# A change to a kernel

A Trainium2 kernel in Tile. Each change is traced through the code before it is run; then its result is given, and at the end why.

## The inputs

From the reference program:

~~~python
kernel_name = 'mk_seq_preln_d2_jaxref_r4_2d83eb'
~~~

The reference program's inputs, by name, type and shape:

~~~text
L0_attn_x: float32 [2, 1024, 512]
L0_attn_Wq: float32 [16, 512, 32]
L0_attn_bq: float32 [16, 32]
L0_attn_Wk: float32 [16, 512, 32]
L0_attn_bk: float32 [16, 32]
L0_attn_Wv: float32 [16, 512, 32]
L0_attn_bv: float32 [16, 32]
L0_attn_Wo: float32 [512, 512]
L0_attn_bo: float32 [512]
L0_ffn_gate_w: float32 [32, 512]
L0_ffn_w_gate_proj: float32 [32, 192, 512]
L0_ffn_w_up_proj: float32 [32, 192, 512]
L0_ffn_w_down_proj: float32 [32, 512, 192]
L1_attn_w_in: float32 [2048, 512]
L1_attn_w_param: float32 [2064, 512]
L1_attn_w_out: float32 [512, 1024]
L1_ffn_lut: float32 [16]
L1_ffn_gate_idx: int32 [1376, 512]
L1_ffn_up_idx: int32 [1376, 512]
L1_ffn_down_idx: int32 [512, 1376]
~~~

## The kernel

This version passes the check below. Parts that the changes do not touch are left out, as marked.

~~~python
from contextlib import ExitStack
from itertools import chain, islice
import concourse.bass as bass
import concourse.tile as tile
from concourse import mybir
from concourse._compat import with_exitstack
F32 = mybir.dt.float32
I32 = mybir.dt.int32
U32 = mybir.dt.uint32
BF16 = mybir.dt.bfloat16
AF = mybir.ActivationFunctionType
ALU = mybir.AluOpType
AX = mybir.AxisListType
PSUM = bass.MemoryType.PSUM
DRAM = bass.MemoryType.DRAM
P = 128
B, T, D = 2, 1024, 512
NT = B * T
NBLK = NT // P
NCC = D // P
LN_EPS = 1e-5
F32_MIN = -3.4028234663852886e38
H, DH = 16, 32
NG = H // 4
TBLK = T // P
E, I, TOPK = 32, 192, 8
NPAIR = E // 2
NHC = 2 * I // P
TT = 512
NTT = NT // TT
CAPB = 5
CAP = CAPB * P
FRONTB = 2
BACK = CAP - FRONTB * P
ROW = D + 1 + E
SH, SD, CT = 16, 64, 8
NHP = SH // 2
NCH = 8
ST = 128
NST = T // ST
NSEQ = ST // 64
SCH = ST // CT
FI, NLUT = 1376, 16
NFC = (FI + P - 1) // P
FTAIL = FI - (NFC - 1) * P
def _moments(nc, g, x_sb, blk, mv):
    stats = g["small"].tile([P, 6], F32, tag="ln_st", name="ln_st")
    nc.vector.bn_stats(stats, x_sb[:, blk, :])
    nc.vector.bn_aggr(mv, stats)
def _norms(nc, g, x_sb, blocks):
    n = len(blocks)
    mv = g["small"].tile([P, n, 2], F32, tag="ln_mv", name="ln_mv")
    for i, blk in enumerate(blocks):
        _moments(nc, g, x_sb, blk, mv[:, i, :])
    rstd = g["small"].tile([P, n], F32, tag="ln_rs", name="ln_rs")
    nc.scalar.activation(rstd, mv[:, :, 1], AF.Sqrt, bias=g["eps"])
    return mv, rstd
def _normed(nc, x_sb, i, blk, norms, pool, row):
    mv, rstd = norms
    xn = pool.tile([P, row[1]], F32, tag=row[0], name="ln_xn")[:, :D]
    nc.vector.tensor_scalar(
        xn, x_sb[:, blk, :], mv[:, i, 0:1], rstd[:, i : i + 1], ALU.subtract, ALU.mult
    )
    return xn
def _turn(nc, g, xn, blk, xnT, psum, tag):
    pt = psum.tile([P, NCC, P], F32, tag=tag, name="ln_pt")
    for cc in range(NCC):
        nc.tensor.transpose(pt[:, cc, :], xn[:, cc * P : (cc + 1) * P], g["ident"])
    nc.scalar.copy(xnT[:, :, blk * P : (blk + 1) * P], pt)
def _layer_norm(nc, g, x_sb, blocks, xnT, pool, psum, tag):
    norms = _norms(nc, g, x_sb, blocks)
    nc.vector.reciprocal(norms[1], norms[1])
    for i, blk in enumerate(blocks):
        xn = _normed(nc, x_sb, i, blk, norms, pool, ("ln_xn", D))
        _turn(nc, g, xn, blk, xnT, psum, tag)
class _Router:
    def __init__(self, tc, g, x_sb, a, pool, rows, acc, left, ready):
# ... lines 78 to 81 left out
        self.earlier = self.mask = None
        self.over = pool.tile([P, 1], I32, tag="over", name="over")
        self.wr = pool.tile([P, NCC, E], F32, tag="wr", name="wr")
        nc.scalar.dma_start(out=self.wr, in_=a["wr"])
        self.ones = pool.tile([P, P], F32, tag="ones", name="ones")
        nc.gpsimd.memset(self.ones, 1.0)
        self.before = pool.tile([P, P], F32, tag="before", name="before")
# ... lines 89 to 92 left out
        self.number = pool.tile([P, NBLK], I32, tag="number", name="number")
        nc.gpsimd.iota(self.number, pattern=[[P, NBLK]], base=0, channel_multiplier=1)
        self.spare = pool.tile([P, NBLK, TOPK], I32, tag="spare", name="spare")
# ... lines 96 to 99 left out
        self.first = pool.tile([P, E], I32, tag="first", name="first")
        nc.gpsimd.iota(self.first, pattern=[[CAP, E]], base=1, channel_multiplier=0)
        self.last = pool.tile([P, E], I32, tag="last", name="last")
        nc.gpsimd.iota(self.last, pattern=[[CAP, E]], base=CAP, channel_multiplier=0)
        self.room = pool.tile([P, E], F32, tag="room", name="room")
    def count(self, more):
        s = self.pool.tile([P, E], F32, tag="earlier", name="earlier", bufs=3)
        if self.earlier is None:
            self.tc.nc.vector.tensor_copy(s, more)
        else:
            self.tc.nc.vector.tensor_tensor(s, self.earlier, more, ALU.add)
        self.earlier = s
    def total(self, bank):
        total = bank("p", [P, E])
        self.tc.nc.tensor.matmul(total, lhsT=self.ones, rhs=self.earlier, start=True, stop=True)
        return total
    def second(self, bank):
        nc = self.tc.nc
        nc.vector.tensor_scalar(
            self.room, self.total(bank), -1.0, float(CAP), ALU.mult, ALU.add
        )
        nc.vector.tensor_scalar(self.room, self.room, float(BACK), None, ALU.min)
        self.earlier = None
    def route(self, blocks, wk, row_of, bank, apart=False):
# ... lines 124 to 128 left out
        mv = g["small"].tile([P, n, 2], F32, tag="ln_mv", name="ln_mv")
# ... lines 130 to 137 left out
        rstd = g["small"].tile([P, n], F32, tag="ln_rs", name="ln_rs")
# ... lines 139 to 142 left out
        logits = wk.tile([P, n, E], F32, tag="logits", name="logits")
# ... lines 144 to 153 left out
        for row in xr:
# ... lines 155 to 157 left out
            xT.append(wk.tile([P, NCC, P], F32, tag="rt_xT", name="rt_xT", bufs=n))
# ... lines 159 to 168 left out
        top = wk.tile([P, n, TOPK], F32, tag="top", name="top")
        left = wk.tile([P, n, E], F32, tag="left", name="left")
# ... lines 171 to 176 left out
        chosen = wk.tile([P, n, E], F32, tag="chosen", name="chosen")
# ... lines 178 to 190 left out
        valid = wk.tile([P, n, E], F32, tag="valid", name="valid")
        key = wk.tile([P, n, E], F32, tag="key", name="key")
        def each(t):
            return t.unsqueeze(1).to_broadcast([P, n, E])
# ... lines 195 to 202 left out
        slot = wk.tile([P, n, TOPK], F32, tag="slot", name="slot")
        for i in range(n):
            nc.vector.max(slot[:, i, :], key[:, i, :])
        idx = self.pool.tile([P, n, TOPK], U32, tag="idx", name="idx", bufs=3)
        none = wk.tile([P, n, TOPK], F32, tag="none", name="none")
# ... lines 208 to 211 left out
        ex = wk.tile([P, n, E], F32, tag="ex", name="ex")
# ... lines 213 to 218 left out
        den = wk.tile([P, n], F32, tag="den", name="den")
# ... lines 220 to 227 left out
        miss = wk.tile([P, n, E], F32, tag="miss", name="miss")
# ... lines 229 to 253 left out
    def finish(self, bank):
        nc = self.tc.nc
        more = self.pool.tile([P, E], F32, tag="more", name="more")
        nc.vector.tensor_tensor(more, self.total(bank), self.room, ALU.subtract)
        most = self.pool.tile([P, 1], F32, tag="most", name="most")
        nc.vector.tensor_reduce(most, more, AX.X, ALU.max)
        nc.vector.tensor_scalar(self.over, most, 0.0, None, ALU.is_gt)
def _after(tc, later, earlier, kind=mybir.DependencyClass.Sync):
    tc.add_manual_dep(
        later.ins, earlier.ins.name, mybir.DependencyInfo(kind, mybir.DependencyReason.DATA)
    )
def _attention(tc, g, x_sb, a, router, gates, load_gates, make_experts):
    nc = tc.nc
    rows, acc, ready = router.rows, router.acc, router.ready
    with ExitStack() as ctx:
        wp = ctx.enter_context(tc.tile_pool(name="at_w", bufs=1, side="right"))
        ps_f = ctx.enter_context(tc.tile_pool(name="at_ps_f", bufs=2, space=PSUM))
        dr = ctx.enter_context(tc.tile_pool(name="at_dr", bufs=2, space=DRAM))
        inner = ctx.enter_context(ExitStack())
        kv = inner.enter_context(tc.tile_pool(name="at_kv", bufs=1))
        wk = inner.enter_context(tc.tile_pool(name="at_wk", bufs=2))
        pp = inner.enter_context(tc.tile_pool(name="at_p", bufs=1))
        rp = inner.enter_context(tc.tile_pool(name="at_row", bufs=4))
        ps_s = inner.enter_context(tc.tile_pool(name="at_ps_s", bufs=4, space=PSUM))
        ps_y = inner.enter_context(tc.tile_pool(name="at_ps_y", bufs=2, space=PSUM))
        def load_x(blocks):
            for blk in blocks:
                nc.sync.dma_start(
                    out=x_sb[:, blk, :], in_=a["x"][blk * P : (blk + 1) * P, :]
                )
        w = {}
        def load_w(n, tag):
            w[n] = wp.tile([P, NCC, D], F32, tag=tag, name=n)
            nc.sync.dma_start(out=w[n], in_=a[n])
        def load_qk(n):
            w[n] = (
                gates.tile([P, NCC, 2 * I], F32, tag="wgu", name=n, bufs=2),
                wp.tile([P, NCC, P], F32, tag=n, name=n),
            )
            for t, c in zip(w[n], (0, 2 * I)):
                nc.sync.dma_start(out=t, in_=a[n][:, :, c : c + t.shape[2]])
# ... lines 295 to 300 left out
        cmask = wp.tile([P, P], F32, tag="cmask", name="cmask")
        nc.scalar.dma_start(out=cmask, in_=a["consts"][:, 3, :])
        bqk = wp.tile([P, 2, NG], F32, tag="bqk", name="bqk")
        nc.scalar.dma_start(out=bqk, in_=a["bqk"])
        bqs = wp.tile([P, NG], F32, tag="bqs", name="bqs")
        bvo = wp.tile([P, 2, D], F32, tag="bvo", name="bvo")
        for i in range(2):
            nc.scalar.dma_start(out=bvo[:, i, :], in_=a["bvo"][i].partition_broadcast(P))
        blank = rp.tile([P, ROW], F32, tag="row", name="blank")
        nc.gpsimd.memset(blank, 0.0)
        nob = wp.tile([P, 1], I32, tag="nob", name="nob")
        nc.gpsimd.iota(nob, pattern=[[0, 1]], base=NT, channel_multiplier=1)
        nc.gpsimd.tensor_copy(blank[:, D : D + 1], nob)
        def clear():
            for n in range(E * CAPB):
                yield rows[1 + n * P : 1 + (n + 1) * P, :], blank
            for n in range(NBLK + 1):
                yield acc[1][n * P : (n + 1) * P, :], blank[:, :D]
            yield acc[0][NT : NT + P, :], blank[:, :D]
        clearing = clear()
        def clear_some(n, after):
            for dst, src in islice(clearing, n):
                t = nc.sync.dma_start(out=dst, in_=src)
                _after(tc, t, after)
                if src is blank:
                    ready.append(t)
        qa = [kv.tile([P, 2, T], F32, tag=f"qa{i}", name=f"qa{i}") for i in range(2)]
        ka = [kv.tile([P, 2, T], F32, tag=f"ka{i}", name=f"ka{i}") for i in range(2)]
        nm = kv.tile([P, 4, P], F32, tag="nm", name="nm")
        xnT = kv.tile([P, NCC, T], F32, tag="xnT", name="xnT")
        v = kv.tile([P, TBLK, H // 2, 3, DH], F32, tag="v", name="v")
# ... lines 332 to 354 left out
        def output_bias(b):
            for blk in range(b * TBLK, (b + 1) * TBLK):
                tc.keep_in_program_order(
                    nc.gpsimd.tensor_tensor(
                        x_sb[:, blk, :], x_sb[:, blk, :], bvo[:, 1, :], ALU.add
                    )
                )
                yield
        def project_v(b):
            for sb in range(TBLK):
                pv = ps_f.tile([P, D], F32, tag="f", name="pv")
# ... lines 366 to 380 left out
        def project_qk(i):
# ... lines 382 to 385 left out
            for hf in range(2):
                tok = slice(hf * 512, (hf + 1) * 512)
                for s, (dst, wn) in enumerate(((q, "wq"), (k, "wk"))):
                    pq = ps_f.tile([P, 512], F32, tag="f", name="pq")
# ... lines 390 to 428 left out
        def maxima(i, psum, tag):
            q, k = qa[i % 2], ka[i % 2]
            mx = mxs[i] = g["small"].tile(
# ... lines 432 to 435 left out
            for unit in units:
                sp = [psum.tile([P, 512], F32, tag=tag, name="sp") for _ in range(2)]
# ... lines 438 to 452 left out
                for hh in range(2):
                    for (tb, pr, k0, k1), (c0, c1) in zip(unit, at):
                        m = mx[:, tb, pr, hh]
                        if k1 == tb + 1:
                            c1 -= P
                            junk = wk.tile([P, P], F32, tag="junk", name="junk", bufs=1)
# ... lines 459 to 469 left out
        def fold(i, hf):
# ... lines 471 to 478 left out
            pt = ps_s.tile([P, 4, P], F32, tag="s", name="nm_ps")
# ... lines 480 to 490 left out
        def finish(i, qt, y):
            gi = i % NG
            sums = dr.tile([4, 512], F32, tag="sums", name="sums")
            inv = dr.tile([4, 512], F32, tag="inv", name="inv")
            raw = wk.tile([P, 2, 512], F32, tag="raw", name="raw", bufs=1)
# ... lines 496 to 500 left out
            sm = g["small"].tile([P, 16], F32, tag="sm", name="sm", bufs=2)
# ... lines 502 to 505 left out
            rb = wk.tile([P, 2, 512], F32, tag="rb", name="rb", bufs=1)
# ... lines 507 to 518 left out
        def scores(i, qt, kb):
# ... lines 520 to 522 left out
            for j in range(4):
                half = slice((j % 2) * 64, (j % 2) * 64 + 64)
                st = ps_s.tile([P, 512], F32, tag="s", name="st")
# ... lines 526 to 534 left out
                if n < TBLK:
                    pT = router.pool.tile([P, ROW], F32, tag=f"row{n}", name="pT")[:, :512]
                else:
                    pT = pp.tile([P, 512], F32, tag=f"p{n}", name="pT")
# ... lines 539 to 565 left out
        def project_out(b, y):
            for tb in range(TBLK):
                po = ps_f.tile([P, D], F32, tag="f", name="po")
                for cc in range(NCC):
                    nc.tensor.matmul(
                        po, lhsT=y[:, cc, tb * P : (tb + 1) * P], rhs=w["wo"][:, cc, :],
                        start=cc == 0, stop=cc == NCC - 1,
                    )
                blk = b * TBLK + tb
                nc.vector.tensor_tensor(x_sb[:, blk, :], x_sb[:, blk, :], po, ALU.add)
                yield
        def run(steps):
            for _ in steps:
                pass
        def route_first():
            ready, sent = [], []
            def bank(tag, shape):
                return ps_f.tile(shape, F32, tag="f", name="rt_" + tag)
            def row_of(blk):
                return rp.tile([P, ROW], F32, tag="row", name="row")
            def routing():
                for blk in range(0, TBLK, 2):
                    while blk > 2 * len(sent) + 2:
                        yield
                    routed = yield from router.route([blk, blk + 1], wk, row_of, bank)
                    ready.append(router.send(routed, range(TOPK)))
                    yield
            def sending():
                for _ in range(TBLK // 2):
                    while not ready:
                        yield
                    yield from ready.pop(0)
                    sent.append(True)
            return routing(), sending()
        def route_last(y):
            experts = make_experts()
            psum = ctx.enter_context(tc.tile_pool(name="rt_ps", bufs=1, space=PSUM))
            router.mask = None
            experts.banks = {"g": (psum, "g", 3), "t": (psum, "t", 2), "o": (ps_f, "f", 2)}
            def bank(tag, shape):
                if tag == "t":
                    return psum.tile(shape, F32, tag="t", name="rt_t", bufs=2)
                return psum.tile(shape, F32, tag="p", name="rt_" + tag)
            def row_of(blk):
                return router.pool.tile(
                    [P, ROW], F32, tag=f"row{blk % TBLK}", name="row"
                )
# ... lines 613 to 616 left out
            for i, blocks in enumerate(parts):
                sk = ctx.enter_context(tc.tile_pool(name=f"rt_wk{i}", bufs=1))
                routes.append(router.route(blocks, sk, row_of, bank, apart=True))
            routed = {}
            def go(r, n=1):
                for _ in range(n):
                    done = advance(routes[r])
                    if done:
                        routed[r] = done[0]
                        run(router.send(routed[r], range(places[r])))
# ... lines 627 to 646 left out
        def advance(routing):
            try:
                next(routing)
            except StopIteration as end:
                return [end.value] if end.value else []
            return []
        def first_groups():
            run(normalise(0))
            nc.vector.tensor_scalar(bqs, bqk[:, 0, :], DH**-0.5, None, ALU.mult)
            run(project_qk(0))
            other = chain(project_v(0), project_qk(1))
            for u, _ in enumerate(maxima(0, ps_s, "s")):
                if u % 3:
                    next(other)
            run(fold(0, 0))
            run(fold(0, 1))
            load_w("wo", "wvo")
        def group(i, beside, sending):
            b, gi = divmod(i, NG)
            if gi == 0:
                yT[0] = wp.tile([P, NG, T], F32, tag="yT", name="yT")
# ... lines 668 to 672 left out
            def one(n):
                nonlocal y
                qt, kb = blocks[n]
                if kb == 0:
                    y = [ps_y.tile([P, 512], F32, tag="y", name="y") for _ in range(2)]
                values(i, qt, kb, made[n], y)
# ... lines 679 to 751 left out
def _look_up(tc, g, a, pool, lut, ffn_w):
    nc = tc.nc
    half = FI // 2
    pieces = []
    for src, dst in (("gidx", "wg"), ("uidx", "wu")):
        for cc in range(NCC):
            for hf in range(2):
                cols = slice(hf * half, (hf + 1) * half)
                pieces.append((P, half, a[src][:, cc, cols], ffn_w[dst][:, cc, cols]))
    for fc in range(NFC - 1):
        pieces.append((P, D, a["didx"][:, fc, :], ffn_w["wd"][:, fc, :]))
    pieces.append((FTAIL, D, a["didx_tail"], ffn_w["wd_tail"]))
    def load(n, width, src, dst):
        idx = pool.tile([P, half], I32, tag="idx", name="idx", bufs=2)[:n, :width]
        nc.sync.dma_start(out=idx, in_=src)
        return idx
    def shorten(idx, n, width, src, dst):
        short = pool.tile([P, half], BF16, tag="short", name="short", bufs=2)[:n, :width]
        nc.scalar.copy(short, idx)
        return short
    idx = load(*pieces[0])
    yield
    short = shorten(idx, *pieces[0])
    for i, (n, width, src, dst) in enumerate(pieces):
        more = pieces[i + 1 : i + 2]
        acc = pool.tile([P, half], F32, tag="acc", name="acc", bufs=2)[:n, :width]
        for k in range(NLUT):
# ... lines 779 to 782 left out
            else:
                hit = pool.tile([P, half], BF16, tag="hit", name="hit", bufs=2)[:n, :width]
# ... lines 785 to 797 left out
def _expert_gates(tc, a, loaded):
    nc = tc.nc
    HB = P // 2
    def load(e, pool, bufs):
        wgu = pool.tile([P, NCC, 2 * I], F32, tag="wgu", name="wgu", bufs=bufs)
        m, t = ((0, P), (HB, 0))[e % 2]
        for s, n in enumerate(("wg", "wu")):
            src = a[n][e // 2]
# ... lines 806 to 809 left out
            nc.sync.dma_start(
                out=wgu[:, :, 2 * P + s * HB : 2 * P + (s + 1) * HB],
                in_=src[:, :, c + t : c + t + HB],
            )
        loaded[e] = wgu
    return load
class _Experts:
    def __init__(self, tc, g, a, router, pools, gates, load_gates, loaded):
# ... lines 818 to 821 left out
        self.banks = {}
        order = [(0, 0), (1, 0), (2, 0), (0, 1), (1, 1)]
        for n in range(3, E):
            order += [(n, 0), (n - 1, 1)]
        self.order = order + [(E - 1, 1)]
        self.xg, self.wds, self.turned, self.made = {}, {}, {}, {}
        self.turn = 0
        self.both = False
    def bank(self, kind, shape, name):
        pool, tag, bufs = self.banks[kind]
        return pool.tile(shape, F32, tag=tag, name=name, bufs=bufs)
    def expert(self, p):
        return E - 1 - self.order[p][0]
    def blocks(self, p):
        return (FRONTB, CAPB - FRONTB)[self.order[p][1]]
    def load_rows(self, p):
        if p >= len(self.order):
            return
        tc, e, n = self.tc, self.expert(p), self.blocks(p)
        back = self.order[p][1]
        xg = self.wk.tile([P, CAPB - FRONTB, ROW], F32, tag="xg", name="xg", bufs=3)[:, :n]
        needed = [
            s for sent in self.router.sent[: 1 + back] for s in chain(*sent[: E - e])
        ]
        r = 1 + e * CAP + back * FRONTB * P
        got = tc.nc.sync.dma_start(
            out=xg,
            in_=self.router.rows[r : r + n * P, :].rearrange("(n p) d -> p n d", p=P),
        )
        for s in needed:
            _after(tc, got, s)
        tc.declare_no_dep(
            got.ins, group="sent", keep=[s.ins for s in needed],
            reason="the others bring no row of this part",
        )
        tc.add_to_no_dep_group("read", got.ins)
        self.xg[p] = xg
    def load_weights(self, n):
# ... lines 860 to 864 left out
        HB = P // 2
        nc = self.tc.nc
        wd = self.wds[n] = self.dw.tile([P, 2, D], F32, tag="wd", name="wd", bufs=4)
        src = self.a["wd"][e // 2]
        nc.sync.dma_start(out=wd[:, 0, :], in_=src[:, e % 2 * 2, :])
        tail = src[e % 2 * HB : (e % 2 + 1) * HB, 1, :]
        for r in (0, HB):
            nc.sync.dma_start(out=wd[r : r + HB, 1, :], in_=tail)
    def begin_turn(self, p):
        if p >= len(self.order):
            return
        nc, n, xg = self.tc.nc, self.blocks(p), self.xg[p]
        most = CAPB - FRONTB
        xgT = self.wk.tile([P, NCC, most * P], F32, tag="xgT", name="xgT", bufs=2)
        tok = self.wk.tile([P, most], U32, tag="tok", name="tok", bufs=4)[:, :n]
        rw = self.wk.tile([P, most], F32, tag="rw", name="rw", bufs=4)[:, :n]
        nc.vector.tensor_copy(rw, xg[:, :, D + 1 + self.expert(p)])
        nc.vector.tensor_copy(tok, xg[:, :, D])
        self.turned[p] = xgT, tok, rw
    def turn_block(self, p, j):
        if p >= len(self.order) or j >= self.blocks(p):
            return
        nc, xg, xgT = self.tc.nc, self.xg[p], self.turned[p][0]
        pt = self.bank("t", [P, NCC, P], "xg_ps")
        for cc in range(NCC):
            nc.tensor.transpose(pt[:, cc, :], xg[:, j, cc * P : (cc + 1) * P], self.g["ident"])
        nc.scalar.copy(xgT[:, :, j * P : (j + 1) * P], pt)
    def gates(self, p, m):
        nc = self.tc.nc
        HB = P // 2
        cols = self.blocks(p) * P
        xgT, wgu = self.turned[p][0], self.loaded[self.expert(p)]
        pg = self.bank("g", [P, (CAPB - FRONTB) * P], "pg")[:, :cols]
        for cc in range(NCC):
            nc.tensor.matmul(
                pg, lhsT=wgu[:, cc, m * P : (m + 1) * P], rhs=xgT[:, cc, :cols],
                start=cc == 0, stop=cc == NCC - 1,
            )
        most = (CAPB - FRONTB) * P
        if m == 0:
            hT = self.wk.tile([P, most], F32, tag="hT", name="hT", bufs=2)
            hU = self.wk.tile([P, FRONTB * P], F32, tag="hU", name="hU", bufs=2)
            s = self.wk.tile([P, most], F32, tag="s", name="s", bufs=3)
            self.made[p] = hT, hU, s
            nc.scalar.activation(s[:, :cols], pg, AF.Silu)
        elif m == 1:
            hT, hU, s = self.made[p]
            nc.vector.tensor_tensor(hT[:, :cols], s[:, :cols], pg, ALU.mult)
        else:
            hU = self.made[p][1]
            s = self.wk.tile([P, most], F32, tag="s", name="s", bufs=3)
            nc.scalar.activation(s[HB:, :cols], pg[:HB], AF.Silu)
            low = cols - P
            for r, c0, c1 in ((0, 0, low), (HB, low, cols)):
                nc.vector.tensor_tensor(
                    hU[r : r + HB, : c1 - c0], s[HB:, c0:c1], pg[HB:, c0:c1], ALU.mult
                )
    def down(self, p, part):
        if p < 0:
            return
        nc = self.tc.nc
        HB = P // 2
        n = self.blocks(p)
        pairs = ((0, n - 1),) + tuple((j,) for j in range(1, n - 1))
        if part >= len(pairs):
            return
        hT, hU, _ = self.made[p]
        wd, (_, tok, rw) = self.wds[self.order[p][0]], self.turned[p]
        pair = pairs[part]
        po = [self.bank("o", [P, D], "yo") for _ in pair]
        for o, j in zip(po, pair):
            nc.tensor.matmul(
                o, lhsT=hT[:, j * P : (j + 1) * P], rhs=wd[:, 0, :], start=True, stop=False
            )
        for o, j in zip(po, pair):
            r, c = (HB, 0) if j == n - 1 else (0, j * P)
            nc.tensor.matmul(
                o, lhsT=hU[r : r + HB, c : c + P], rhs=wd[r : r + HB, 1, :],
                start=False, stop=True,
            )
        for o, j in zip(po, pair):
            y = self.wk.tile([P, D], F32, tag="y", name="y", bufs=6)
            nc.scalar.activation(y, o, AF.Copy, scale=rw[:, j : j + 1])
            to = self.turn % 2 if self.both else 1
            nc.gpsimd.indirect_dma_start(
                out=self.router.acc[to][:, :],
                out_offset=bass.IndirectOffsetOnAxis(ap=tok[:, j : j + 1], axis=0),
                in_=y, in_offset=None, compute_op=ALU.add,
            )
            self.turn += 1
    def part(self, p):
        back = self.order[p - 1] if p else (0, 0)
        if back[1]:
            self.load_weights(back[0] + 3)
# ... lines 959 to 963 left out
        self.down(p - 1, 0)
# ... lines 965 to 968 left out
        self.down(p - 1, 1)
# ... lines 970 to 972 left out
    def ahead(self):
# ... lines 974 to 983 left out
        for p in range(2):
            back = self.order[p]
            self.gates(p, 0)
            self.begin_turn(p + 1)
# ... lines 988 to 990 left out
            self.down(p - 1, 0)
# ... lines 992 to 996 left out
    def rest(self, sends, fetch):
        tc, a = self.tc, self.a
        nc = tc.nc
        with ExitStack() as ctx:
            def pool(name, bufs, space=None):
                kw = {} if space is None else {"space": space}
                return ctx.enter_context(
                    tc.tile_pool(name=name, bufs=bufs, reuse_waits="tile", **kw)
                )
            self.banks = {
                "g": (pool("se_ps_g", 4, PSUM), "g", 4),
                "t": (pool("se_ps_t", 2, PSUM), "t", 2),
                "o": (pool("se_ps_o", 2, PSUM), "o", 2),
            }
            lk = pool("se_lk", 1)
            self.both = True
            def send(k):
                for routed, places in sends:
                    if places == [k]:
                        for _ in self.router.send(routed, places):
                            pass
# ... lines 1018 to 1021 left out
            lut = lk.tile([P, NLUT], F32, tag="lut", name="lut")
            nc.scalar.dma_start(out=lut, in_=a["lut"][0].partition_broadcast(P))
            look_up = _look_up(tc, self.g, a, lk, lut, self.ffn_w)
            next(look_up)
            for p in range(2, len(self.order)):
                n, back = self.order[p]
                if p == 2:
                    send(2)
                elif not back and n < TOPK:
                    send(n)
                for i, _ in enumerate(self.part(p)):
                    for _ in range(1 + back + (i == 0)):
                        next(look_up, None)
                if back and n >= TOPK:
                    next(fetch, None)
            for i in range(2):
                self.down(len(self.order) - 1, i)
            for _ in chain(look_up, fetch):
                pass
def _left_over(tc, g, x_sb, a, left, acc):
    nc = tc.nc
    with ExitStack() as ctx:
        wp = ctx.enter_context(tc.tile_pool(name="ex_w", bufs=1))
        wk = ctx.enter_context(tc.tile_pool(name="ex_wk", bufs=1))
        ps_g = ctx.enter_context(tc.tile_pool(name="ex_ps_g", bufs=3, space=PSUM))
        ps_u = ctx.enter_context(tc.tile_pool(name="ex_ps_u", bufs=3, space=PSUM))
        ps_o = ctx.enter_context(tc.tile_pool(name="ex_ps_o", bufs=2, space=PSUM))
        dr = ctx.enter_context(tc.tile_pool(name="ex_dr", bufs=1, space=DRAM))
        wT = dr.tile([E, NT], F32, tag="wT", name="wT")
        for grp in range(NBLK // 4):
            lw = wk.tile([P, 4, E], F32, tag="lw", name="lw")
# ... lines 1053 to 1056 left out
            pt = ps_o.tile([P, P], F32, tag="o", name="wt_ps")
            nc.tensor.transpose(pt, lw.rearrange("p b e -> p (b e)"), g["ident"])
            wt = wk.tile([P, P], F32, tag="wt", name="wt")
# ... lines 1060 to 1063 left out
        for tt in range(NTT):
            blocks = range(tt * (TT // P), (tt + 1) * (TT // P))
            xnT = wk.tile([P, NCC, TT], F32, tag="xnT", name="xnT")
# ... lines 1067 to 1072 left out
            for pair in range(NPAIR):
                w = {}
                for n, m in (("wg", 2 * I), ("wu", 2 * I), ("wd", D)):
                    w[n] = wp.tile([P, NCC if n != "wd" else NHC, m], F32, tag=n, name=n)
                    nc.sync.dma_start(out=w[n], in_=a[n][pair])
                rw = wk.tile([P, NHC, TT], F32, tag="rw", name="rw")
                e0, e1 = (wT[2 * pair + e, tok] for e in range(2))
                nc.scalar.dma_start(out=rw[:, 0, :], in_=e0.partition_broadcast(P))
                nc.scalar.dma_start(out=rw[: P // 2, 1, :], in_=e0.partition_broadcast(P // 2))
                nc.scalar.dma_start(out=rw[P // 2 :, 1, :], in_=e1.partition_broadcast(P // 2))
                nc.scalar.dma_start(out=rw[:, 2, :], in_=e1.partition_broadcast(P))
                hT = wk.tile([P, NHC, TT], F32, tag="hT", name="hT")
                for c in range(NHC):
                    pg = ps_g.tile([P, TT], F32, tag="g", name="pg")
                    pu = ps_u.tile([P, TT], F32, tag="u", name="pu")
# ... lines 1088 to 1096 left out
                    s = wk.tile([P, TT], F32, tag="s", name="s", bufs=2)
# ... lines 1098 to 1100 left out
                for j, blk in enumerate(blocks):
                    po = ps_o.tile([P, D], F32, tag="o", name="po")
                    for c in range(NHC):
                        nc.tensor.matmul(
                            po, lhsT=hT[:, c, j * P : (j + 1) * P], rhs=w["wd"][:, c, :],
                            start=c == 0, stop=c == NHC - 1,
                        )
                    nc.vector.tensor_tensor(x_sb[:, blk, :], x_sb[:, blk, :], po, ALU.add)
        nc.sync.dma_start(out=acc[:NT, :].rearrange("(n p) d -> p n d", p=P), in_=x_sb)
def _state_space(tc, g, a, w, acc, x3, then):
    nc = tc.nc
    HB = P // 2
    NROW = B * SCH
    with ExitStack() as ctx:
        def pool(name, bufs, space=None):
            kw = {} if space is None else {"space": space}
            return ctx.enter_context(
                tc.tile_pool(name=name, bufs=bufs, reuse_waits="tile", **kw)
            )
        one = pool("ss_one", 1)
        xp = pool("ss_x", 2)
        big = pool("ss_big", 2)
        wk = pool("ss_wk", 2)
        ps_f = pool("ss_ps_f", 2, PSUM)
        ps_t = pool("ss_ps_t", 2, PSUM)
        ps_c = pool("ss_ps_c", 1, PSUM)
        dr = pool("ss_dr", 3, DRAM)
        tri = one.tile([P, P], F32, tag="tri", name="tri")
        nc.scalar.dma_start(out=tri, in_=a["consts"][:, 1, :])
        wdt = one.tile([P, NCC, SH], F32, tag="wdt", name="wdt")
        nc.scalar.dma_start(out=wdt, in_=a["wdt"])
        mask = one.tile([P, P], F32, tag="mask", name="mask")
        nc.vector.tensor_scalar(mask, tri, 1.0, 1e30, ALU.subtract, ALU.mult)
        def block(st, b):
            return (b * T + st * ST) // P
        xs, xT, cs_rows, csT, gate, ft = {}, {}, {}, {}, {}, {}
        def prepare(st):
            x = xs[st] = xp.tile([P, B, D], F32, tag="x", name="x", bufs=3)
            part = wk.tile([P, B, D], F32, tag="part", name="part", bufs=1)
            for b in range(B):
                r = slice(block(st, b) * P, (block(st, b) + 1) * P)
                nc.sync.dma_start(out=x[:, b, :], in_=acc[0][r, :])
                nc.sync.dma_start(out=part[:, b, :], in_=acc[1][r, :])
            mv = g["small"].tile([P, B, 2], F32, tag="ln_mv", name="ln_mv")
            for b in range(B):
                nc.vector.tensor_tensor(x[:, b, :], x[:, b, :], part[:, b, :], ALU.add)
                stats = g["small"].tile([P, 6], F32, tag="ln_st", name="ln_st")
                nc.vector.bn_stats(stats, x[:, b, :])
                nc.vector.bn_aggr(mv[:, b, :], stats)
            rstd = g["small"].tile([P, B], F32, tag="ln_rs", name="ln_rs")
# ... lines 1151 to 1153 left out
            t = xT[st] = xp.tile([P, NCC, B, ST], F32, tag="xT", name="xT")
            for b in range(B):
                xn = wk.tile([P, D], F32, tag="xn", name="xn")
# ... lines 1157 to 1160 left out
                pt = ps_t.tile([P, NCC, P], F32, tag="t", name="xn_ps")
# ... lines 1162 to 1165 left out
            pd = ps_t.tile([P, B, SH], F32, tag="t", name="dt_ps")
# ... lines 1167 to 1172 left out
            dt = wk.tile([P, B, SH], F32, tag="dt", name="dt", bufs=1)
            nc.vector.tensor_copy(dt, pd)
            dt_rows = dr.tile([B, ST, SH], F32, tag="dt_rows", name="dt_rows")
            nc.sync.dma_start(out=dt_rows.rearrange("b p h -> p b h"), in_=dt)
            d = wk.tile([NROW, P], F32, tag="d", name="d", bufs=1)
# ... lines 1178 to 1180 left out
            neg = wk.tile([NROW, P], F32, tag="neg", name="neg", bufs=1)
# ... lines 1182 to 1186 left out
            la = wk.tile([NROW, P], F32, tag="la", name="la", bufs=1)
            def order(ap):
                return ap.rearrange("n (t h) -> n h t", t=CT)
            nc.vector.tensor_tensor(
                la.rearrange("n (h t) -> n h t", t=CT), order(neg), order(d), ALU.subtract
            )
            yield
            pt = ps_t.tile([P, NROW], F32, tag="t", name="la_ps")
            nc.tensor.transpose(pt, la, g["ident"][:NROW, :NROW])
            laT = wk.tile([P, NROW], F32, tag="laT", name="laT", bufs=1)
            nc.vector.tensor_copy(laT, pt)
            pc = ps_t.tile([P, P + NROW], F32, tag="t", name="cs_ps")
            nc.tensor.matmul(pc[:NROW, :P], lhsT=laT, rhs=tri, start=True, stop=True)
            nc.tensor.matmul(pc[:, P:], lhsT=tri, rhs=laT, start=True, stop=True)
            c = csT[st] = wk.tile([P, NROW], F32, tag="csT", name="csT", bufs=3)
            nc.vector.tensor_copy(c, pc[:, P:])
            nc.vector.tensor_copy(la, pc[:NROW, :P])
            rows = cs_rows[st] = dr.tile([B, NSEQ, NCH, P], F32, tag="cs_rows", name="cs_rows")
            nc.sync.dma_start(out=rows.rearrange("b s c p -> (b s c) p"), in_=la)
            yield
        def features(st):
            f = ft[st] = {}
            def group(wn, c0):
                pf = ps_f.tile([P, B, ST], F32, tag="f", name="pf")
                for cc in range(NCC):
                    nc.tensor.matmul(
                        pf, lhsT=w[wn][:, cc, c0 : c0 + P], rhs=xT[st][:, cc],
                        start=cc == 0, stop=cc == NCC - 1,
                    )
                return pf
            for n, wn in (("b", "wb"), ("c", "wc"), ("x", "win")):
                f[n] = big.tile([P, SCH, SH, CT], F32, tag="ft_" + n, name="ft_" + n)
                for hp in range(NHP):
                    pf = group(wn, hp * P)
                    for b in range(B):
                        for h2 in range(2):
                            dst = f[n][b * HB : (b + 1) * HB, :, 2 * hp + h2, :]
                            src = pf[h2 * HB : (h2 + 1) * HB, b, :].rearrange(
                                "p (c t) -> p c t", t=CT
# ... lines 1226 to 1232 left out
            gate[st] = big.tile([P, B, NHP, ST], F32, tag="gate", name="gate")
# ... lines 1234 to 1240 left out
        def rows_of(c):
            return [(s, b, b * SCH + s * NCH + c) for s in range(NSEQ) for b in range(B)]
        def begin(k):
            st, c = divmod(k, NCH)
            f = ft[st]
            csb = wk.tile([P, NSEQ, B, P], F32, tag="csb", name="csb", bufs=3)
# ... lines 1247 to 1250 left out
            pt = ps_t.tile([P, 2, NSEQ, P], F32, tag="t", name="bx_ps")
# ... lines 1252 to 1254 left out
            bx = wk.tile([P, 2, NSEQ, B, SD], F32, tag="bx", name="bx")
            nc.scalar.copy(bx.rearrange("p k s b d -> p k s (b d)"), pt)
            dec = wk.tile([P, NSEQ, B, P], F32, tag="dec", name="dec")
# ... lines 1258 to 1264 left out
            if c < NCH - 1:
                xd = wk.tile([P, NSEQ, B, SD], F32, tag="xd", name="xd")
# ... lines 1267 to 1271 left out
            if c > 0:
                ec = wk.tile([P, NSEQ, P], F32, tag="ec", name="ec")
# ... lines 1274 to 1276 left out
                cd = wk.tile([P, NSEQ, P], F32, tag="cd", name="cd")
                nc.gpsimd.tensor_tensor(cd, f["c"][:, c :: NCH, :], ec, ALU.mult)
            return bx, dec, xd, cd, ec
        def weights(k, dec):
            st, c = divmod(k, NCH)
            f = ft[st]
            ps_cb = [
                ps_c.tile([P, NSEQ, P], F32, tag=f"cb{b}", name=f"cb{b}") for b in range(B)
# ... lines 1285 to 1293 left out
            wgt = wk.tile([P, NSEQ, B, P], F32, tag="wgt", name="wgt")
# ... lines 1295 to 1298 left out
        def products(k, bx, xd, cd, ec, wgt):
            st, c = divmod(k, NCH)
            last = c == NCH - 1
            if not last:
                ps_st = ps_c.tile([P, NSEQ, SD], F32, tag="st", name="ps_st")
# ... lines 1304 to 1310 left out
            ps_y = ps_c.tile([P, NSEQ, P], F32, tag="y", name="ps_y")
# ... lines 1312 to 1330 left out
            if not last:
                new = wk.tile([P, NSEQ, SD], F32, tag="state", name="state")
# ... lines 1333 to 1350 left out
        def project_out(st):
            for b in range(B):
                po = ps_t.tile([P, D], F32, tag="t", name="so")
# ... lines 1354 to 1363 left out
        def step(it, n=1):
            for _ in range(n):
                next(it, None)
# ... lines 1367 to 1402 left out
def _feed_forward(tc, g, wg, wu, wd, x3, out):
    nc = tc.nc
    with ExitStack() as ctx:
        def pool(name, bufs, space=None):
            kw = {} if space is None else {"space": space}
            return ctx.enter_context(
                tc.tile_pool(name=name, bufs=bufs, reuse_waits="tile", **kw)
            )
# ... lines 1411 to 1415 left out
        def rows(fc):
            return FTAIL if fc == NFC - 1 else P
        def tokens(tt):
            return [b * TBLK + 2 * tt + i for i in range(2) for b in range(B)]
        def normalise(tt):
            x = wk.tile([P, TT // P, D], F32, tag="x", name="x")
            xT = wk.tile([P, NCC, TT], F32, tag="xT", name="xT")
            for j, blk in enumerate(tokens(tt)):
                nc.sync.dma_start(out=x[:, j, :], in_=x3[blk * P : (blk + 1) * P, :])
            _layer_norm(nc, g, x, range(TT // P), xT, wk, ps_t, "t")
            return x, xT
        def down(tt, hT, x):
            for j, blk in enumerate(tokens(tt)):
                po = ps_o.tile([P, D], F32, tag="o", name="po")
                for fc in range(NFC):
                    n = rows(fc)
                    nc.tensor.matmul(
                        po, lhsT=hT[:n, fc, j * P : (j + 1) * P], rhs=wd[:n, fc, :],
                        start=fc == 0, stop=fc == NFC - 1,
                    )
                nc.vector.tensor_tensor(x[:, j, :], x[:, j, :], po, ALU.add)
                nc.sync.dma_start(out=out[blk * P : (blk + 1) * P, :], in_=x[:, j, :])
        ready = normalise(0)
        pending = None
        for tt in range(NTT):
            x, xT = ready
            hT = wk.tile([P, NFC, TT], F32, tag="hT", name="hT")
            for fc in range(NFC):
                n = rows(fc)
                pg = ps_g.tile([P, TT], F32, tag="g", name="pg")
                pu = ps_u.tile([P, TT], F32, tag="u", name="pu")
# ... lines 1447 to 1455 left out
                s = wk.tile([P, TT], F32, tag="s", name="s")
# ... lines 1457 to 1465 left out
def kernel_body(ctx: ExitStack, tc: tile.TileContext, a: dict, out: bass.AP):
    nc = tc.nc
    const = ctx.enter_context(tc.tile_pool(name="const", bufs=1))
    small = ctx.enter_context(tc.tile_pool(name="small", bufs=4))
    dram = ctx.enter_context(tc.tile_pool(name="dram", bufs=1, space=DRAM))
    ident = const.tile([P, P], F32, tag="ident", name="ident")
    nc.scalar.dma_start(out=ident, in_=a["consts"][:, 0, :])
    eps = const.tile([P, 1], F32, tag="eps", name="eps")
# ... lines 1474 to 1477 left out
    rows = dram.tile([1 + E * CAP + NT * TOPK, ROW], F32, tag="rows", name="rows")
    acc = [dram.tile([NT + P, D], F32, tag=f"acc{i}", name=f"acc{i}") for i in range(2)]
    x3 = dram.tile([NT, D], F32, tag="x3", name="x3")
    ffn_w = {
        "wg": dram.tile([P, NCC, FI], F32, tag="f_wg", name="f_wg"),
        "wu": dram.tile([P, NCC, FI], F32, tag="f_wu", name="f_wu"),
        "wd": dram.tile([P, NFC - 1, D], F32, tag="f_wd", name="f_wd"),
        "wd_tail": dram.tile([FTAIL, D], F32, tag="f_wdt", name="f_wdt"),
    }
    left = dram.tile([NT, E], F32, tag="left", name="left")
    first = ExitStack()
    pool = first.enter_context(tc.tile_pool(name="route", bufs=1))
    with tc.tile_pool(name="tokens", bufs=1, side="right") as tok:
        x_sb = tok.tile([P, NBLK, D], F32, tag="x", name="x_sb")
        router = _Router(tc, g, x_sb, a, pool, rows, acc, left, [])
        gates = first.enter_context(tc.tile_pool(name="se_w", bufs=1))
        loaded = {}
        load_gates = _expert_gates(tc, a, loaded)
        def make_experts():
            pools = [
                first.enter_context(tc.tile_pool(name=n, bufs=1, reuse_waits="tile"))
                for n in ("se_wk", "se_dw")
            ]
            return _Experts(tc, g, a, router, pools, gates, load_gates, loaded)
# ... lines 1502 to 1507 left out
    wo = second.enter_context(
        tc.tile_pool(name="ss_wo", bufs=1, side="right", reuse_waits="tile")
    )
    third = ExitStack()
    wf = third.enter_context(
        tc.tile_pool(name="ss_wf", bufs=1, side="right", reuse_waits="tile")
    )
    w = {n: wf.tile([P, NCC, m], F32, tag=n, name=n)
         for n, m in (("wb", SH * SD), ("wc", SH * SD), ("win", 2 * SH * SD))}
    w["wout"] = wo.tile([P, NHP, D], F32, tag="wout", name="wout")
    def fetch():
        for n in ("wb", "wc", "win"):
            for c in range(0, w[n].shape[2], 512):
                nc.sync.dma_start(out=w[n][:, :, c : c + 512], in_=a[n][:, :, c : c + 512])
                yield
        nc.sync.dma_start(out=w["wout"], in_=a["wout"])
        yield
# ... lines 1525 to 1529 left out
    def last_weights():
        third.close()
        lw = second.enter_context(
            tc.tile_pool(name="ff_w", bufs=1, side="right", reuse_waits="tile")
        )
        wg = lw.tile([P, NCC, FI], F32, tag="wg", name="wg")
        wu = lw.tile([P, NCC, FI], F32, tag="wu", name="wu")
# ... lines 1537 to 1539 left out
        wd = lw.tile([P, NFC, D], F32, tag="wd", name="wd")
# ... lines 1541 to 1546 left out
def _constants():
    import numpy as np
    head, tok = np.divmod(np.arange(P), CT)
    time = tok * SH + head
    tri = (time[:, None] <= time[None, :]).astype(np.float32)
    strict = (time[:, None] > time[None, :]).astype(np.float32)
    causal = np.triu(np.full((P, P), F32_MIN, np.float32), k=1)
    return np.ascontiguousarray(
        np.stack([np.eye(P, dtype=np.float32), tri, strict, causal], axis=1)
    )
# ... lines 1557 to 1559 left out
    def rows(m):
        k, n = m.shape
        return m.reshape(k // P, P, n).transpose(1, 0, 2)
    def heads(w):
        return rows(w.transpose(1, 0, 2).reshape(D, H * DH))
    def experts(w):
        return w.reshape(NPAIR, 2 * I, NCC, P).transpose(0, 3, 2, 1)
    params = i["L1_attn_w_param"].reshape(SH, 1 + 2 * SD, D)
    down = i["L1_ffn_down_idx"].T
# ... lines 1569 to 1596 left out
def kernel(**inputs):
# ... lines 1598 to 1604 left out
    for name, arr in layout(inputs).items():
        arrays[f"in_{name}_dram"] = arr
        aps[name] = nc.dram_tensor(
            f"in_{name}_dram", arr.shape, _mybir.dt.from_np(arr.dtype), kind="ExternalInput"
        ).ap()
    out = nc.dram_tensor("out_0_dram", (NT, D), F32, kind="ExternalOutput").ap()
# ... lines 1611 to 1615 left out
~~~

## The check

Each version is built for the chip and then run in the instruction-level simulator with its race detector on. The run must end, and the outputs must be finite and agree with the reference within bounds. A version can fail by a data race, a semaphore race, a deadlock, NaN or inf, wrong values, a read of memory that it has not written, or a refusal by the build. The simulator fills memory that was never written with NaN and refuses most reads of bytes that still belong to an earlier tile. Tile gives a tile its slot at its first write; tiles of one tag take their slots in the order in which the code first writes them, while other ready work may be reordered; a deadlock over slots is found when the kernel is built.

## Change 1, to the kernel above

~~~diff
--- before.py
+++ after.py
@@ -914,34 +914,35 @@
             hU = self.made[p][1]
             s = self.wk.tile([P, most], F32, tag="s", name="s", bufs=3)
             nc.scalar.activation(s[HB:, :cols], pg[:HB], AF.Silu)
-            low = cols - P
-            for r, c0, c1 in ((0, 0, low), (HB, low, cols)):
+            for r, c0, c1 in ((0, 0, cols - P), (HB, P, cols)):
                 nc.vector.tensor_tensor(
                     hU[r : r + HB, : c1 - c0], s[HB:, c0:c1], pg[HB:, c0:c1], ALU.mult
                 )
-    def down(self, p, part):
+    def down(self, p):
         if p < 0:
             return
         nc = self.tc.nc
         HB = P // 2
         n = self.blocks(p)
-        pairs = ((0, n - 1),) + tuple((j,) for j in range(1, n - 1))
-        if part >= len(pairs):
-            return
         hT, hU, _ = self.made[p]
         wd, (_, tok, rw) = self.wds[self.order[p][0]], self.turned[p]
-        pair = pairs[part]
+        pair = (0, n - 1) + tuple(range(1, n - 1))
         po = [self.bank("o", [P, D], "yo") for _ in pair]
         for o, j in zip(po, pair):
             nc.tensor.matmul(
                 o, lhsT=hT[:, j * P : (j + 1) * P], rhs=wd[:, 0, :], start=True, stop=False
             )
         for o, j in zip(po, pair):
-            r, c = (HB, 0) if j == n - 1 else (0, j * P)
-            nc.tensor.matmul(
-                o, lhsT=hU[r : r + HB, c : c + P], rhs=wd[r : r + HB, 1, :],
-                start=False, stop=True,
-            )
+            if j in (0, n - 1):
+                pieces = ((HB if j else 0, 0, D),)
+            else:
+                pieces = ((0, 0, D // 2), (HB, D // 2, D))
+            for r, c0, c1 in pieces:
+                c = (j - 1 if r else j) * P
+                nc.tensor.matmul(
+                    o[:, c0:c1], lhsT=hU[r : r + HB, c : c + P], rhs=wd[r : r + HB, 1, c0:c1],
+                    start=False, stop=c1 == D,
+                )
         for o, j in zip(po, pair):
             y = self.wk.tile([P, D], F32, tag="y", name="y", bufs=6)
             nc.scalar.activation(y, o, AF.Copy, scale=rw[:, j : j + 1])
@@ -961,12 +962,11 @@
         yield
         for j in range(2):
             self.turn_block(p + 1, j)
-        self.down(p - 1, 0)
+        self.down(p - 1)
         yield
         self.gates(p, 1)
         yield
         self.turn_block(p + 1, 2)
-        self.down(p - 1, 1)
         self.gates(p, 2)
         self.load_rows(p + 3)
         yield
@@ -988,7 +988,7 @@
             yield
             for j in range(2):
                 self.turn_block(p + 1, j)
-            self.down(p - 1, 0)
+            self.down(p - 1)
             yield
             self.gates(p, 1)
             yield
@@ -1004,9 +1004,9 @@
                     tc.tile_pool(name=name, bufs=bufs, reuse_waits="tile", **kw)
                 )
             self.banks = {
-                "g": (pool("se_ps_g", 4, PSUM), "g", 4),
+                "g": (pool("se_ps_g", 3, PSUM), "g", 3),
                 "t": (pool("se_ps_t", 2, PSUM), "t", 2),
-                "o": (pool("se_ps_o", 2, PSUM), "o", 2),
+                "o": (pool("se_ps_o", 3, PSUM), "o", 3),
             }
             lk = pool("se_lk", 1)
             self.both = True
@@ -1034,8 +1034,7 @@
                         next(look_up, None)
                 if back and n >= TOPK:
                     next(fetch, None)
-            for i in range(2):
-                self.down(len(self.order) - 1, i)
+            self.down(len(self.order) - 1)
             for _ in chain(look_up, fetch):
                 pass
 def _left_over(tc, g, x_sb, a, left, acc):
~~~

### Trace

1. Hunks in order.
- `gates`, m == 2: the upper half of `hU` now takes columns `P..cols` instead of `low..cols`; touches `hU`, `s`, `pg`.
- `down`: loses `part`; `pair` holds all n blocks, so n tiles of tag "o" ("f" in `ahead`); a middle block's second matmul becomes two half-column matmuls from partitions 0 and 64 into one `o`.
- `part`: one `down(p - 1)` call, the second call removed.
- `ahead`: call signature only.
- `rest`: PSUM pool "g" 4 to 3, "o" 2 to 3.
- End of `rest`: one final `down`.

2. Shapes. FRONTB = 2, CAPB = 5, so a front part has n = 2, cols = 256, and a back part n = 3, cols = 384. `hU` is `[P, FRONTB * P]` = 256 columns. HB = 64.

3. Writes of `hU`. For cols = 256: (0, 0, 128) writes `hU[0:64, 0:128]` with block 0; (64, 128, 256) writes `hU[64:128, 0:128]` with block 1, as before. For cols = 384: (0, 0, 256) writes `hU[0:64, 0:256]` with blocks 0 and 1; (64, 128, 384) writes `hU[64:128, 0:256]` with blocks 1 and 2. Width 256 fits the tile exactly. `s[HB:, :cols]` and `pg` are written over all `cols` columns, so the wider read has a writer. One SBUF input and one PSUM input, a legal pair for VectorE.

4. Reads of `hU` in `down`. n = 2: `pair = (0, 1)`. j = 0: piece (0, 0, 512), c = 0, block 0. j = 1: r = 64, c = (1 - 1) * 128 = 0, block 1. Both match step 3. n = 3: `pair = (0, 2, 1)`. j = 2: r = 64, c = 128, `hU[64:128, 128:256]` holds source columns 256..384, block 2. j = 1, first piece: r = 0, c = 128, `hU[0:64, 128:256]`, block 1, output columns 0..256. Second piece: r = 64, c = 0, `hU[64:128, 0:128]`, block 1, output columns 256..512. Every read has a writer with the right tokens.

5. Is `wd[r : r + HB, 1, c0:c1]` the same weight on both halves? `for r in (0, HB): nc.sync.dma_start(out=wd[r : r + HB, 1, :], in_=tail)` puts the tail on both. The column slices of `rhs` and `o` agree, so the arithmetic is right.

6. Accumulation flags for the middle block. The first matmul has `start=True` and writes all 128 partitions by 512 columns, setting every written-bit of the bank. The two pieces have `start=False` and add on columns 0..256 and 256..512. `stop=c1 == D` is false for the first piece and true for the second. The Trainium skill, "PSUM — Partial Sum Buffer", says the last-matmul flag has no effect on the hardware. Sums are whole; columns 0..256 simply end without their own stop flag.

7. PSUM space in `rest`: 3 + 2 + 3 = 8 banks, as the earlier 4 + 2 + 2. Each `o` is 512 fp32 = 2 KiB, one bank. `pg` is 384 fp32, padded to one bank.

8. Slots of "o". In `rest`, n = 3 needs three live tiles and `bufs` is 3. They are read by the `activation` Copy at the end of the same `down`, and the previous `down`'s tiles are released by their own copies, whose own output needs only `y` slots (`bufs=6`) freed by earlier scatter DMAs. No cycle forms. Could a three-block `down` run on the two "f" banks of `ahead`? The loop is `for p in range(2)`, calling `down(-1)`, which returns, and `down(0)`, with `order[0] = (0, 0)`, a front part, n = 2. Two tiles, two slots. `down(1)` and later are called under the banks of `rest`; the first back part is `order[3] = (0, 1)`, brought down in `part(4)`.

9. Slots of "g" at 3. Each `pg` is read within its own `gates` call: Silu for m = 0, the product for m = 1, Silu and two products for m = 2. No `pg` is held across calls, so fewer banks only shorten the overlap. The readers wait on `s` (3), `hT` (2), `hU` (2). `hT` of part p is first written in `gates(p, 1)` and needs the slot of part p - 2, whose `down` stood in `part(p - 1)`. Moving the middle block earlier releases `hT`, `hU` sooner, not later.

10. Removed call `down(p - 1, 1)`: its matmuls, copy and scatter now sit in the single call. `self.turn` still advances in block order 0, 2, 1, so the `acc` alternation is the same. No manual `_after` edge lived in the removed lines.

11. Neighbours on TensorE, n = 3. Issue order: three full-height matmuls into banks A (j = 0), B (j = 2), C (j = 1); then rows 0..63 into A; rows 64..127 into B; rows 0..63 into C columns 0..256; rows 64..127 into C columns 256..512. The operands' start partition selects the row tile. The Trainium skill, "TensorE: Matmul & The Clock Gate", states that matmuls start and end in program order, but that matmuls on distinct row groups run concurrently, starting a few nanoseconds apart. So order of start and end does not keep two such writes apart.

12. Do two row tiles write one bank at once? A and B are separate tiles, hence separate banks: that is why `pair` begins `(0, n - 1)`. B then C: separate banks again. The last two are different: `o[:, 0:256]` from r = 0 and `o[:, 256:512]` from r = 64 are slices of the same `o`, one 2 KiB bank, both on partitions 0..127, so all four quadrants are shared. The Trainium skill, "PSUM — Partial Sum Buffer", says different row tiles may not access one bank at the same time, that software has to synchronise them, and that such writes raise the collision error at four or more fp32 columns; a different address in the same bank and quadrant still collides. Here each is 256 columns.

13. What stands between those two matmuls? Nothing is traced between them in `for r, c0, c1 in pieces`. Their columns are disjoint, so no data dependency links them, and Tile gives two TensorE instructions on one bank queue order only, which is not enough across row tiles. No `_after` edge is added. In the earlier code each `o` got one 64-row matmul only, after a full-height one. The new pair is an unordered bank conflict, met first at `down(3)` in `part(4)` and again for each of the 32 back parts.

14. Parts of `part`, `ahead`, `rest` and `load_weights` are left out; the finding rests on the printed lines of `down`.

15. Weighing. Indices, values, space and slots close in steps 3 to 10. The one fault is the pair of half-column matmuls from row tiles 0 and 64 into one bank, present in every back part regardless of data. The missing stop flag on the first piece ranks below it. The forecast is a PSUM bank conflict reported as a data race, with a smaller chance that a builder check refuses the pair first.

Verdict before the run: it fails with a data race (chance of passing: 14 in 100).

### Result

The version failed with a data race.

~~~text
PsumBankConflict: PSUM bank conflict (core 0): PE WRITE(yo_11687) and the earlier PE WRITE(yo_11687) both use PSUM bank 5, partitions 0-31, and nothing orders them: the earlier instruction is PE instruction #1822 and engine PE is only synchronized with PE instructions through #1804. PSUM collision: two Tensor Engine matmuls from different row tiles (stationary operands at SBUF partitions 0 and 64, tiling mode 64x128) write the same PSUM bank quadrant (partitions 0-127 and 0-127) without ordering. The PE array runs different row tiles of one tiling mode concurrently; on trn2 this is NRT error 1004 (PSUM_COLLISION) at 4 or more fp32 columns per matmul and silently wrong sums at 1-2 columns.
Prior Instruction I-11693 :  PE Matmult out=[dt.float32@yo_11687_set:[[512, 128], [1, 256]]] in=[dt.float32@wd_5835_set+512:[[1024, 64], [1, 256]], dt.float32@hU_11553_set+128:[[256, 64], [1, 128]]] start_tensor_calc=False stop_tensor_calc=False tile_size=(64, 128) tile_position=(0, 0) 
Current Instruction I-11694 :  PE Matmult out=[dt.float32@yo_11687_set+256:[[512, 128], [1, 256]]] in=[dt.float32@wd_5835_set+66304:[[1024, 64], [1, 256]], dt.float32@hU_11553_set+16384:[[256, 64], [1, 128]]] start_tensor_calc=False stop_tensor_calc=True tile_size=(64, 128) tile_position=(64, 0)  update:S[PE_49]+=2
~~~

## Trying a fix

Steps 12 and 13 found it: I-11693 and I-11694 are the middle block's pieces, row tiles 0 and 64, both in bank 5's yo_11687. Columns 0 to 256 and 256 to 512 share that bank. One row tile for the whole middle tail removes the pair.

~~~diff
--- before.py
+++ after.py
@@ -937,5 +937,5 @@
                 pieces = ((HB if j else 0, 0, D),)
             else:
-                pieces = ((0, 0, D // 2), (HB, D // 2, D))
+                pieces = ((0, 0, D),)
             for r, c0, c1 in pieces:
                 c = (j - 1 if r else j) * P
~~~

Each `o` now takes one full-height matmul and one 64-row matmul, so no two row tiles of one tiling mode meet in one `o`. For j = 1, c = 128 reads block 1 from `hU[0:64, 128:256]`, and the sum ends with its stop flag. The copy of block 1 in `hU[64:128, 0:128]` goes unread, which is harmless. The single `down` and three "o" banks stay. The remaining risk is a second fault, in slots or order, behind the conflict. Chance of passing: 88 in 100.

The patched version passed the check.

The run confirms that one 64-row tile per `o` removes the conflict; the patched version was not run on a chip. It cures the fault without added order, and keeps the single `down` and three "o" banks. It gives up the split of the middle tail over two row tiles. In a back part, rows 64 to 127 of `hU` still take block 1, which nothing reads there; `(HB, P, cols)` in `gates` could shrink to the last block, with the index `c` changed to match, but that was not run. In a front part block 1 is the last block, and its copy in those rows is read.

## Why change 1 failed

The rule comes from the message and the Trainium skill, "PSUM — Partial Sum Buffer": writes from different row tiles of one tiling mode into one bank and quadrant collide when nothing orders them, disjoint columns or not. At 256 columns a chip would raise error 1004 too.

Before the change, `pairs` gave the tails from rows 0 and 64 separate `po` tiles, hence separate banks, and each `o` took just one 64-row matmul.

The trace in hindsight. Steps 12 and 13 decided it: two slices of one `o`, from `r = 0` and `r = 64`, with nothing between them. Step 4's `c = 128` and `c = 0` match the `hU` offsets in the message.

The result settles step 15's doubt: the build did not refuse the pair. The lesser item, `stop=c1 == D` false on the first piece, is absent from the patched version, where the one piece ends at `D`; its effect alone is not run. Step 13's `down(3)` follows from the printed calls, though the message does not name the part. For step 8, `route_last` prints the "f" banks, but the call of `ahead` is left out, so that placing is likely.

To carry over. When a change brings together matmuls from different row tiles (operands that start at partitions 0 and 64 here), in one accumulation or not, check whether their outputs share a PSUM bank and a 32-partition quadrant. Disjoint columns and queue order do not keep such writes of one tiling mode apart; separate banks, or a synchronisation between the two, do.
